# A change to a kernel

A Trainium2 kernel in raw Bass. Each change is traced through the code before it is run; then its result is given, and at the end why.

## The inputs

From the reference program:

~~~python
kernel_name = 'mk_seq_postln_d1_jaxref_r8_3904c6'
_drawn_inputs = setup_inputs
def setup_inputs(seed: int=0):
    np.random.seed(seed)
    _w = jnp.asarray
    def _L0_attn_setup():
        import jax, jax.numpy as jnp
        import numpy as np
        D_MODEL, N_HEADS, BATCH, SEQ = (128, 16, 2, 256)
        def get_freqs(seq, n_dim):
            inv_freq = 1.0 / 10000.0 ** (jnp.arange(0, n_dim, 2, dtype=jnp.float32) / n_dim)
            pos = jnp.arange(seq, dtype=jnp.float32)
            return pos[:, None] * inv_freq[None, :]
        def rope(x, freq):
            cos = jnp.cos(freq)[None, :, None, :]
            sin = jnp.sin(freq)[None, :, None, :]
            x1, x2 = (x[..., ::2], x[..., 1::2])
            r1 = x1 * cos - x2 * sin
            r2 = x1 * sin + x2 * cos
            return jnp.stack([r1, r2], axis=-1).reshape(x.shape)
        key = jax.random.key(seed)
        ks = jax.random.split(key, 5)
        w_scale = 0.01
        return {'x': jax.random.normal(ks[0], (BATCH, SEQ, D_MODEL), dtype=jnp.float32), 'qw': jax.random.normal(ks[1], (D_MODEL, D_MODEL), dtype=jnp.float32) * w_scale, 'kw': jax.random.normal(ks[2], (D_MODEL, D_MODEL), dtype=jnp.float32) * w_scale, 'vw': jax.random.normal(ks[3], (D_MODEL, D_MODEL), dtype=jnp.float32) * w_scale, 'ow': jax.random.normal(ks[4], (D_MODEL, D_MODEL), dtype=jnp.float32) * w_scale}
    _L0_attn_in = _L0_attn_setup()
    def _L0_ffn_setup():
        import jax, jax.numpy as jnp
        import numpy as np
        B, S, D, F, E, K = (4, 256, 128, 512, 4, 2)
        key = jax.random.key(seed)
        k = jax.random.split(key, 6)
        x = jax.random.normal(k[0], (B, S, D), jnp.float32)
        router_w = jax.random.normal(k[1], (D, E), jnp.float32) * D ** (-0.5)
        router_b = jnp.zeros((E,), jnp.float32)
        w1 = jax.random.normal(k[2], (E, D, F), jnp.float32) * 0.02
        w3 = jax.random.normal(k[3], (E, D, F), jnp.float32) * 0.02
        w2 = jax.random.normal(k[4], (E, F, D), jnp.float32) * 0.02
        return {'x': x, 'router_w': router_w, 'router_b': router_b, 'w1': w1, 'w3': w3, 'w2': w2}
    _L0_ffn_in = _L0_ffn_setup()
    _d = {'L0_attn_x': _L0_attn_in['x'], 'L0_attn_qw': _L0_attn_in['qw'], 'L0_attn_kw': _L0_attn_in['kw'], 'L0_attn_vw': _L0_attn_in['vw'], 'L0_attn_ow': _L0_attn_in['ow'], 'L0_ffn_router_w': _L0_ffn_in['router_w'], 'L0_ffn_router_b': _L0_ffn_in['router_b'], 'L0_ffn_w1': _L0_ffn_in['w1'], 'L0_ffn_w3': _L0_ffn_in['w3'], 'L0_ffn_w2': _L0_ffn_in['w2']}
    _x0 = _d['L0_attn_x']
    _d['L0_attn_x'] = jax.random.normal(jax.random.fold_in(jax.random.key(seed), 1), (2, 1024, 128), dtype=_x0.dtype)
    del _x0
    return _d
def setup_inputs(seed=0):
    import zlib
    import numpy as np
    out = dict(_drawn_inputs(seed))
    spreads = {'L0_ffn_router_b': (0.0, 0.8)}
    factors = {'L0_attn_qw': 8.0,
     'L0_attn_kw': 8.0,
     'L0_attn_vw': 8.0,
     'L0_attn_ow': 8.0,
     'L0_ffn_router_w': 8.0,
     'L0_ffn_w1': 6.408,
     'L0_ffn_w3': 6.392,
     'L0_ffn_w2': 6.372}
    for name, (base, spread) in spreads.items():
        noise = np.random.default_rng([zlib.crc32(name.encode()), seed]).standard_normal(out[name].shape)
        drawn = base * np.exp(spread * noise) if base else spread * noise
        out[name] = jnp.asarray(drawn.astype(out[name].dtype))
    for name, factor in factors.items():
        out[name] = (out[name] * factor).astype(out[name].dtype)
    return out
~~~

## The kernel

This version passes the check below. Parts that the changes do not touch are left out, as marked.

~~~python
from contextlib import ExitStack
import numpy as np
import concourse.bass as bass
from concourse import mybir
F32 = mybir.dt.float32
F32R = mybir.dt.float32r
BF16 = mybir.dt.bfloat16
ALU = mybir.AluOpType
ACT = mybir.ActivationFunctionType
AX = mybir.AxisListType
P = 128
B, S, D = 2, 1024, 128
H = 16
DH = D // H
E, F = 4, 512
T = B * S
EPS = 1e-5
GH = 4
QD = P // GH
NG = H // GH
GROUPS = B * NG
CH = 512
NC = S // CH
CHUNKS = T // CH
TI = CH // P
NB = CH // QD
KT = S // P
QROWS = 3 * DH + 2
KROWS = 3 * DH
MASKED = -1e30
FT = F // P
UNITS = E * FT
S_UNITS = [(0, j, 0) for j in range(CH // QD)]
S_UNITS += [(1, j, half) for j in range(CH // QD, S // QD) for half in range(2)]
T_UNITS = [(c, kt, h) for c in range(NC) for kt in range(TI * (c + 1)) for h in range(GH)]
NS = len(S_UNITS)
NT = len(T_UNITS)
SEG_S = [sum(u[0] == c for u in S_UNITS) for c in range(NC)]
SEG_T = [sum(u[0] == c for u in T_UNITS) for c in range(NC)]
NPV = NT // GH
SB = 3
TB = 3
HB = 4
PB = 3
C_STEPS = 14
C_FROM, C_EVERY = 6, 3
PROJ_FIRST = 6
PROJ_AT = (4, 9, 13)
S_LATE, S_EARLY = 0, 4
MROWS_AT, NORM_AT, MROWS0_AT, NORM0_AT = 5, 12, 21, 27
def stage_plan(with_s, with_t):
    s_units = S_UNITS if with_s else []
    t_units = [(u, 0) for u in T_UNITS[GH:]] if with_t else []
    t_units += [(u, 1) for u in T_UNITS[:GH]] if with_s else []
    def s_work(units):
        return sum(60 + min(CH, QD * (j + 1) - half * CH) for _, j, half in units)
    def t_work(units):
        return sum(60 + CH - P * max(0, kt - TI * c) for (c, kt, _), _ in units)
    plan = []
    done_s = 0
    if not with_t:
        for unit in s_units:
            if done_s in PROJ_AT:
                plan.append(("P", PROJ_FIRST + PROJ_AT.index(done_s)))
            plan.append(("S", *unit))
            done_s += 1
            if done_s == SEG_S[0] + 5:
                plan.append(("MROWS", 0))
    for x, ((c, kt, h), ahead) in enumerate(t_units):
        at = T_UNITS.index((c, kt, h)) + NT * ahead
        plan.append(("T", c, kt, h, ahead))
        if not with_s and at >= C_FROM and (at - C_FROM) % C_EVERY == 0 and (at - C_FROM) // C_EVERY < C_STEPS:
            plan.append(("C", (at - C_FROM) // C_EVERY))
        part = min(1, t_work(t_units[S_LATE:x + 1]) / max(1, t_work(t_units[S_LATE:len(t_units) - S_EARLY])))
        while done_s < len(s_units) and s_work(s_units[:done_s + 1]) <= part * s_work(s_units):
            plan.append(("S", *s_units[done_s]))
            done_s += 1
        if h == GH - 1 and with_t:
            if kt >= 1:
                plan.append(("PV", c, kt - 1))
            else:
                before = NC - 1 if ahead else c - 1
                plan.append(("PV", before, TI * (before + 1) - 1))
                plan.append(("OCOPY", before))
        if with_t and at == MROWS_AT:
            plan.append(("MROWS", NC - 1))
        if with_t and at == NORM_AT:
            plan.append(("NORM", NC - 1))
        if with_s and with_t and at == MROWS0_AT:
            plan.append(("MROWS", 0))
        if with_t and at == NORM0_AT:
            plan.append(("NORM", 0))
    assert done_s == len(s_units)
    if not with_s:
        plan.append(("PV", NC - 1, KT - 1))
        plan.append(("OCOPY", NC - 1))
        plan.append(("NORM", NC - 1))
    plan.append(("END",))
    uses = iter(range(len(plan)))
    return [(*step, next(uses)) if step[0] in ("MROWS", "NORM") else step for step in plan]
PROLOGUE = stage_plan(True, False)
STEADY = stage_plan(True, True)
LAST = stage_plan(False, True)
SMALL_0 = sum(x[0] in ("MROWS", "NORM") for x in PROLOGUE)
SMALL = sum(x[0] in ("MROWS", "NORM") for x in STEADY)
PIECE = 3 * E * F // (GROUPS - 2)
assert NS % SB == 0 and NT % TB == 0 and NPV % PB == 0
W2_LAG = 3
EO_STEP = TR_STEP = FT + W2_LAG
Y_STEP = TR_STEP + 1
VAR_STEP = Y_STEP + UNITS - FT
RSTD_STEP = VAR_STEP + 1
Z_STEP = VAR_STEP + 3
HEAD = Z_STEP + 1 - UNITS
assert HEAD + C_STEPS <= HEAD + UNITS and Y_STEP + UNITS > Z_STEP
def transformer_block(nc, x_tok, x_feat, qw, kw, vw, ow, router_w, router_b, w_all,
                      cos_t, sin_t, ident_d, mask_d, tri_d, out):
    nc.disable_value_cache = True
    ctx = ExitStack()
    with ctx:
        def sb(name, shape, dt=F32):
            return ctx.enter_context(nc.sbuf_tensor(name, shape, dt))
        def sem(name):
            return ctx.enter_context(nc.semaphore(name))
        bank = [ctx.enter_context(nc.psum_tensor(f"bank{i}", [P, CH], F32)) for i in range(8)]
        s_bank, t_bank, o_bank, small_bank = bank[0:3], bank[3:6], bank[6], bank[7]
        q_dram = nc.dram_tensor("q_scratch", (B * H, QROWS, S), F32).ap()
        k_dram = nc.dram_tensor("k_scratch", (B * H, QD, S), F32).ap()
        cos_sb, sin_sb = sb("cos_sb", [P, S]), sb("sin_sb", [P, S])
        ident = sb("ident", [P, P])
        mask_f = sb("mask_f", [P, QD])
        ident_b, mask_b = sb("ident_b", [P, P], BF16), sb("mask_b", [P, QD], BF16)
        tri = sb("tri", [P, 2, E * E])
        wqk = sb("wqk", [P, 4, D])
        wv, wo = sb("wv", [P, D]), sb("wo", [P, D])
        rw, rb = sb("rw", [P, E]), sb("rb", [P, E])
        xT = sb("xT", [P, T])
        x_res = sb("x_res", [P, T // P, D])
        w_raw = sb("w_raw", [P, PIECE])
        w_hi, w_lo = sb("w_hi", [P, 3 * E * F], F32R), sb("w_lo", [P, 3 * E * F], F32R)
        by_cos, by_sin = sb("by_cos", [P, 2, CH]), sb("by_sin", [P, 2, CH])
        roped = sb("roped", [P, 2, CH])
        rope_hi, rope_lo = sb("rope_hi", [P, 2, CH]), sb("rope_lo", [P, 2, CH])
        q_op = [sb(f"q_op{u}", [P, S // QD, GH, QD], F32R) for u in range(2)]
        k_op = [sb(f"k_op{u}", [P, S], F32R) for u in range(2)]
        v_op = [sb(f"v_op{u}", [P, KT, GH, QD]) for u in range(2)]
        num = sb("num", [P, PB, GH, CH])
        maxima = sb("maxima", [P, 2, S // QD])
        neg_max = [sb(f"neg_max{c}", [P, 2 * CH // QD]) for c in range(NC)]
        max_rows = [sb(f"max_rows{c}", [2 * CH // QD, P]) for c in range(NC)]
        o_sb = [sb(f"o_sb{c}", [P, CH]) for c in range(NC)]
        rden = sb("rden", [P, TI, GH])
        merged = sb("merged", [P, GROUPS + 1, S // P, QD])
        v_tok = sb("v_tok", [P, T // P, D])
        mg_w, mg_t, x1_w, x1_tw = (sb(n, [P, CH]) for n in ("mg_w", "mg_t", "x1_w", "x1_tw"))
        resid = sb("resid", [P, CH])
        x1 = xT[:, :].rearrange("p (t d) -> p t d", d=D)
        flat = [q_op[u][:, :, :, :].rearrange("p j h q -> p (j h q)") for u in range(2)]
        x1_hi, x1_lo = flat[0][:, 0:T], flat[0][:, T:2 * T]
        stats, mv = sb("stats", [P, TI, 6]), sb("mv", [P, TI, 2])
        veps, rstd, minus_half = sb("veps", [P, TI]), sb("rstd", [P, TI]), sb("minus_half", [P, TI])
        logits = sb("logits", [P, TI, E])
        gt, ge = sb("gt", [P, TI, E, E]), sb("ge", [P, TI, E, E])
        rank, chosen = sb("rank", [P, TI, E]), sb("chosen", [P, TI, E])
        top, expd, gsum = sb("top", [P, TI]), sb("expd", [P, TI, E]), sb("gsum", [P, TI])
        gates = sb("gates", [P, T // P, E])
        hid_hi, hid_lo = (flat[1][:, i * HB * CH:(i + 1) * HB * CH].rearrange("p (n t) -> p n t", n=HB)
                          for i in range(2))
        hid, silu_sb, eo_sb = num[:, 0, :, :], num[:, 1, 0:2, :], num[:, 1, 2:4, :]
        y_sb, z_sb = (num[:, 2, i, :].rearrange("p (i d) -> p i d", i=TI) for i in range(2))
        ld_proj, ld_v, ld_tab, ld_res, ld_small = (sem(n) for n in (
            "ld_proj", "ld_v", "ld_tab", "ld_res", "ld_small"))
        ld_x = [sem(f"ld_x{ch}") for ch in range(CHUNKS)]
        ld_w = sem("ld_w")
        zeros_stored = sem("zeros_stored")
        ops_filled = sem("ops_filled")
        q_loaded = [[sem(f"q_loaded{u}{c}") for c in range(NC)] for u in range(2)]
        k_loaded = [[sem(f"k_loaded{u}{c}") for c in range(NC)] for u in range(2)]
        v_laid = [sem(f"v_laid{u}") for u in range(2)]
        rot_ready, proj_ready, turned, roped_ready, hi_ready, lo_ready = (sem(n) for n in (
            "rot_ready", "proj_ready", "turned", "roped_ready", "hi_ready", "lo_ready"))
        hilo_stored = [sem(f"hilo_stored{i}") for i in range(2)]
        v_proj, v_cleared, v_copied = (sem(n) for n in ("v_proj", "v_cleared", "v_copied"))
        s_ready, s_reduced = sem("s_ready"), sem("s_reduced")
        t_ready, t_exped = sem("t_ready"), sem("t_exped")
        masked, pv_done, o_copied = sem("masked"), sem("pv_done"), sem("o_copied")
        max_split, small_ready, small_read = sem("max_split"), sem("small_ready"), sem("small_read")
        rows_loaded = [sem(f"rows_loaded{c}") for c in range(NC)]
        dve_step, dve_turn, pool_turn = sem("dve_step"), sem("dve_turn"), sem("pool_turn")
        w_split, w_hi_done, small_cast = sem("w_split"), sem("w_hi_done"), sem("small_cast")
        c_mg, c_mgt, c_mgs, c_y, c_var, c_rstd, c_x1, c_x1t, c_hi, c_log, c_lo, c_exp, c_store, c_top = (
            sem(n) for n in ("c_mg", "c_mgt", "c_mgs", "c_y", "c_var", "c_rstd", "c_x1", "c_x1t",
                             "c_hi", "c_log", "c_lo", "c_exp", "c_store", "c_top"))
        c_done = sem("c_done")
        f_ab, f_silu, f_hid, f_hi, f_lo, f_eo, f_tr, f_y = (sem(n) for n in (
            "f_ab", "f_silu", "f_hid", "f_hi", "f_lo", "f_eo", "f_tr", "f_y"))
        f_w2 = sem("f_w2")
        c_step, f_step = sem("c_step"), sem("f_step")
        f_var, f_rstd, f_z = sem("f_var"), sem("f_rstd"), sem("f_z")
        out_stored = sem("out_stored")
        block = ctx.enter_context(nc.Block())
        @block.sync
        def _(sp):
            sp.sem_inc(out_stored, 16)
            for w, i in ((qw, 0), (kw, 2)):
                sp.dma_start(wqk[:, i, :], w).then_inc(ld_proj, 16)
            for ch in range(CHUNKS):
                sp.dma_start(xT[:, ch * CH:(ch + 1) * CH], x_feat[:, ch * CH:(ch + 1) * CH]).then_inc(ld_x[ch], 16)
                if ch == 0:
                    sp.dma_start(cos_sb[:, :], cos_t).then_inc(ld_tab, 16)
                    sp.dma_start(sin_sb[:, :], sin_t).then_inc(ld_tab, 16)
                    sp.dma_start(wv[:, :], vw).then_inc(ld_v, 16)
            for dst, src in ((ident[:, :], ident_d), (mask_f[:, :], mask_d)):
                sp.dma_start(dst, src).then_inc(ld_small, 16)
            sp.wait_ge(ops_filled, 1)
            sp.dma_start(q_dram[:, KROWS:QROWS, :],
                         flat[0][0:B * H * 2, 0:S].bitcast(F32))\
                .then_inc(zeros_stored, 16)
            sp.wait_ge(ops_filled, 2)
            for b in range(B):
                sp.dma_start(k_dram[b * H:(b + 1) * H, KROWS:QD, :], k_op[0][:, :].bitcast(F32))\
                    .then_inc(zeros_stored, 16)
            def load_q(n, u, c):
                for h in range(GH):
                    sp.dma_start(q_op[u][h * QD:h * QD + QROWS, c * NB:(c + 1) * NB, h, :].bitcast(F32),
                                 q_dram[bass.ds(n * GH + h, 1), :, c * CH:(c + 1) * CH]
                                 .rearrange("g r t -> (g r) t")).then_inc(q_loaded[u][c], 16)
            def load_k(n, u, c):
                sp.dma_start(k_op[u][:, c * CH:(c + 1) * CH].bitcast(F32),
                             k_dram[bass.ds(n * GH, GH), :, c * CH:(c + 1) * CH]
                             .rearrange("g r t -> (g r) t")).then_inc(k_loaded[u][c], 16)
            def store(n):
                ch, is_k = divmod(n, 2)
                b, c = divmod(ch, NC)
                cols = slice(c * CH, (c + 1) * CH)
                heads = slice(b * H, (b + 1) * H)
                dram = k_dram if is_k else q_dram
                hi_at, lo_at = ((0, 2), 1) if is_k else ((0, 1), 2)
                sp.wait_ge(hi_ready, n + 1)
                for r in hi_at:
                    sp.dma_start(dram[heads, r * DH:(r + 1) * DH, cols],
                                 rope_hi[:, n % 2, :])\
                        .then_inc(hilo_stored[n % 2], 16)
                sp.wait_ge(lo_ready, n + 1)
                sp.dma_start(dram[heads, lo_at * DH:(lo_at + 1) * DH, cols],
                             rope_lo[:, n % 2, :])\
                    .then_inc(hilo_stored[n % 2], 16)
            def stored(chunks):
                for i in range(2):
                    sp.wait_ge(hilo_stored[i], 3 * 16 * chunks)
# ... lines 251 to 324 left out
            def lay_v(g, b, u):
                pool.tensor_copy(v_op[u][:, :, :, 0:DH],
                                 v_tok[:, bass.ds(b * KT, KT), bass.ds(g * GH * DH, GH * DH)]
                                 .rearrange("p k (h d) -> p k h d", h=GH)).then_inc(v_laid[u], 1)
# ... lines 329 to 360 left out
            def between(ch, r, first=False):
                if r == 2:
                    pool.wait_ge(c_var, ch + 1)
                    pool.tensor_tensor(rstd[:, :], veps[:, :], minus_half[:, :], ALU.pow).then_inc(c_rstd, 1)
            def experts(ch, n):
                if 1 <= n <= UNITS:
                    m = n - 1
                    pool.wait_ge(f_hi, ch * UNITS + m + 1)
                    pool.wait_ge(f_w2, ch * UNITS + m + 1)
                    pool.tensor_tensor(hid_lo[:, m % HB, :], hid[:, m % HB, :], hid_hi[:, m % HB, :].bitcast(F32),
                                       ALU.subtract).then_inc(f_lo, 1)
                if n == RSTD_STEP:
                    pool.wait_ge(f_var, ch + 1)
                    pool.tensor_tensor(rstd[:, :], veps[:, :], minus_half[:, :], ALU.pow).then_inc(f_rstd, 1)
# ... lines 375 to 466 left out
            def experts_hi(ch, n):
                if 1 <= n <= UNITS:
                    m = n - 1
                    act.wait_ge(f_hid, ch * UNITS + m + 1 + 2)
                    act.wait_ge(f_w2, ch * UNITS + m + 1)
                    act.activation(hid_hi[:, m % HB, :], hid[:, m % HB, :], ACT.Copy).then_inc(f_hi, 1)
                if n >= EO_STEP and (n - EO_STEP) % FT == 0 and n < EO_STEP + UNITS:
                    e = (n - EO_STEP) // FT
                    act.wait_ge(f_w2, ch * UNITS + (FT * (e + 1) + HB))
                    act.wait_ge(f_tr, ch * E + e + 1)
                    act.activation(eo_sb[:, e % 2, :], bank[4 + e % 2][:, :], ACT.Copy).then_inc(f_eo, 1)
            def experts_silu(ch, n):
                if n < UNITS:
                    act.wait_ge(f_ab, ch * UNITS + n + 1)
                    act.wait_ge(f_hid, ch * UNITS + n + 1)
                    act.activation(silu_sb[:, n % 2, :], bank[2 * (n % 2)][:, :], ACT.Silu).then_inc(f_silu, 1)
# ... lines 483 to 500 left out
        def _(dve):
# ... lines 502 to 504 left out
            def step_done(ins, looped=None):
                steps[0] += 1
                ins.then_inc(dve_step, 1)
                dve.wait_ge(dve_step, steps[0])
# ... lines 509 to 517 left out
            def split_rope(n):
                dve.wait_ge(hi_ready, n + 1)
                if n >= 2:
                    dve.wait_ge(hilo_stored[n % 2], 3 * 16 * (n // 2))
                dve.tensor_tensor(rope_lo[:, n % 2, :].bitcast(F32R), roped[:, n % 2, :], rope_hi[:, n % 2, :],
                                  ALU.subtract).then_inc(lo_ready, 1)
# ... lines 524 to 599 left out
            def variance(src, step_sem, chain, var_sem):
                for i in range(TI):
                    dve.bn_stats(stats[:, i, :], src(i)).then_inc(step_sem, 1)
                for i in range(TI):
                    dve.wait_ge(step_sem, chain + (i + 1))
                    dve.sem_inc(dve_turn, 1)
                    dve.bn_aggr(mv[:, i, :], stats[:, i, :]).then_inc(step_sem, 1)
                dve.wait_ge(step_sem, chain + 2 * TI)
                dve.tensor_scalar(veps[:, :], mv[:, :, 1], EPS, None, ALU.add).then_inc(var_sem, 1)
            def normalise(src, dst, done_sem):
                for i in range(TI):
                    ins = dve.tensor_scalar(dst(i), src(i), mv[:, i, 0:1], rstd[:, i:i + 1], ALU.subtract, ALU.mult)
                ins.then_inc(done_sem, 1)
            def between(ch, r, first=False):
                C_CHAIN = 1 + 2 * TI + 11
                turns = bank[0] if first else bank[7]
                def then(ins, k):
                    ins.then_inc(c_step, 1)
                    dve.wait_ge(c_step, ch * C_CHAIN + k)
# ... lines 619 to 736 left out
                def once(semaphore, value, key):
                    if key not in seen:
                        seen.add(key)
                        pe.wait_ge(semaphore, value)
# ... lines 741 to 884 left out
def kernel(**inputs):
# ... lines 886 to 908 left out
    args = [nc.dram_tensor(f"in_{n}", a.shape, mybir.dt.from_np(a.dtype), kind="ExternalInput").ap()
            for n, a in arrays.items()]
    out = nc.dram_tensor("out_tokens", (T, D), F32, kind="ExternalOutput").ap()
# ... lines 912 to 915 left out
~~~

## The check

Each version is built for the chip and then run in the instruction-level simulator with its race detector on. The run must end, and the outputs must be finite and agree with the reference within bounds. A version can fail by a data race, a semaphore race, a deadlock, NaN or inf, wrong values, a read of memory that it has not written, or a refusal by the build. The simulator fills memory that was never written with NaN and refuses most reads of bytes that still belong to an earlier tile.

## Change 1, to the kernel above

~~~diff
--- before.py
+++ after.py
@@ -46,7 +46,7 @@
 C_FROM, C_EVERY = 6, 3
 PROJ_FIRST = 6
 PROJ_AT = (4, 9, 13)
-S_LATE, S_EARLY = 0, 4
+S_LATE, S_EARLY = -2, 3
 MROWS_AT, NORM_AT, MROWS0_AT, NORM0_AT = 5, 12, 21, 27
 def stage_plan(with_s, with_t):
     s_units = S_UNITS if with_s else []
~~~

### Trace

1. The diff has one hunk: `S_LATE, S_EARLY = 0, 4` becomes `-2, 3`. Both names are read only in `part = min(1, t_work(t_units[S_LATE:x + 1]) / max(1, t_work(t_units[S_LATE:len(t_units) - S_EARLY])))`. This alters where S steps fall in the plans, so it touches the order of work on `s_bank`, `maxima`, `neg_max`, `max_rows` and their semaphores. No shape, operand or allocation changes.

2. Sizes. NC = 2, TI = 4, GH = 4. `T_UNITS` has 16 entries for c = 0 and 32 for c = 1, so NT = 48. `S_UNITS` has 16 entries for c = 0, then 16·2 = 32 for c = 1, so NS = 48. `SEG_S` = [16, 32].

3. PROLOGUE, `stage_plan(True, False)`: does the new slice lose S steps? The loop under `if not with_t:` emits all 48 S units before any T, with `("MROWS", 0)` after 16 + 5 = 21 of them. `done_s` is already 48 when the T loop starts, so `while done_s < len(s_units)` never runs. The prologue is unchanged.

4. LAST, `stage_plan(False, True)`: `s_units` is empty and 44 T units remain. The denominator slice `t_units[-2:41]` is empty, and `max(1, 0)` = 1 avoids a division by zero. No S step is placed, so this plan is unchanged.

5. STEADY: `t_units = T_UNITS[4:]` plus four units with ahead = 1, 48 in all. Python reads a start of -2 as index 46. The denominator slice is `t_units[46:45]`, which is empty, so the denominator is 1. The numerator slice `t_units[46:x + 1]` is empty for every x ≤ 45.
   - x = 0: part = 0. The first S unit costs 60 + 32 = 92, and 92 <= 0 is false. Nothing is emitted.
   - x = 17: part = 0, still no S.
   - x = 45: slice [46:46], part = 0.
   - x = 46: one unit, (0, 0, 2), work 60 + 512 = 572, part = min(1, 572) = 1. All 48 S units are emitted here.
   - x = 47: the last ahead T unit.

   `assert done_s == len(s_units)` holds, so plan construction does not refuse it.

6. What did the old constants give? The denominator was `t_units[0:44]`: 4·(444+316+188) + 4·(5·572+948) = 3792 + 15232 = 19024. At x = 17 the numerator was 3792 + 6·572 = 7224, part about 0.38. Total S work is 5312 + 9152 + 5312 = 19776, so about 7510 was allowed: all 16 chunk-0 units (5312) and six more (2088). Thus 22 S units stood before at = 21, close to the prologue's 21.

7. Now MROWS. `if with_s and with_t and at == MROWS0_AT` appends `("MROWS", 0)` at at = 21, which is x = 17. In the prologue the same step follows S units of the group being prepared, so it delivers that group's chunk-0 maxima. In STEADY none of the next group's S units has been emitted by x = 17; they come 29 T units later. Could MROWS 0 mean the current group? Its current T units for c = 0 ended at at = 15, before 21, and the first ahead units need chunk-0 rows. It therefore serves the next group.

8. The ahead T units at x = 44, 45 and 46 also precede the S block. `load_q` brings `QROWS = 3 * DH + 2` rows, two beyond the rope rows, and the names `neg_max`, `max_rows` and `rows_loaded` indicate that the negative maxima fill those two. So these T units depend on a result computed from S units queued later.

9. Does this end as a hang? The names give the chain: `s_ready` from S on the TensorE queue, `s_reduced` and `max_split` from VectorE, then MROWS signalling `small_ready`, then `rows_loaded`, then T. The Trainium skill states that matmuls start and complete in program order. If MROWS or an ahead T unit waits for the next group's count, TensorE stops at x = 17 or x = 44 and never reaches the S units that would supply it: a cycle. The body of `stage` and `split_max`, which holds those waits, is left out.

10. Correction to step 9's certainty: if the omitted waits were derived from plan position instead of per-group totals, the early MROWS would take old `maxima`, and the failure would be stale rows, a race or wrong values. A shift in softmax is partly forgiving, so a finite result could not be excluded on that path. Totals such as `NS` and `SEG_S` and count semaphores favour the per-group reading.

11. Other places: MROWS for NC - 1 at at = 5 uses S units of the preceding stage, which still all precede it. NORM, PV and OCOPY positions depend on `at`, `kt` and `h` only. Space is unaffected.

12. Weighing: the certain fact is that consumers of the next group's chunk-0 maxima now precede every producer in one in-order queue. The forecast is a deadlock, with a race or wrong values as the lesser alternative.

Verdict before the run: it deadlocks (chance of passing: 4 in 100).

### Result

The version deadlocked.

~~~text
DeadlockException: Deadlock detected!
simulate(): machine quiescent with 7 timeline(s) still parked — deadlock:
  Core 0: DVE waits for PE, PE waits for DVE.
  The program has branches, so an instruction said to be still to come may never run.
  Core 0: DVE is stuck at I-3516 (TensorCopy, kernel.py:575): small_ready (Sem141) is 3 and must be >= 4. PE I-5941 (Matmult, kernel.py:793) adds 1 on each pass of its loop, and PE is stuck in that loop at I-10951; 15 more instructions would add to it.
  Core 0: PE is stuck at I-10951 (FusedRegOps, just before kernel.py:793): max_split (Sem140) is 2 and must be >= 3. DVE I-3714 (TensorScalarPtr, kernel.py:550) would add 1, but comes 41 instructions after I-3516, where DVE is stuck; 5 more instructions would add to it.
  Core 0: SP is stuck at I-223 (DMACopy, kernel.py:281): small_read (Sem142) is 3 and must be >= 4. DVE I-3488 (TensorCopy, kernel.py:575) adds 1 on each pass of its loop, and DVE is stuck in that loop at I-3516; 15 more instructions would add to it.
  Core 0: PL is stuck at I-666 (EventSemaphore, just before kernel.py:345): t_exped (Sem136) is 25 and must be >= 39. ACT I-1266 (Activation, kernel.py:428) adds 1 on each pass of its loop, and ACT is stuck in that loop at I-1453; 187 more instructions would add to it.
  Core 0: ACT is stuck at I-1453 (Activation, kernel.py:428): t_ready (Sem135) is 22 and must be >= 23. PE I-5920 (Matmult, kernel.py:769) adds 1 on each pass of its loop, and PE is stuck in that loop at I-10951; 187 more instructions would add to it.
~~~

## Trying a fix

Steps 5, 7 and 9 found it. PE, stopped before `kernel.py:793` with `max_split` at 2, needs 3; DVE's next `max_split` increment lies 41 instructions beyond its own wait, where `small_ready` is 3 and PE must supply 4. Clamping the wrapped slice start restores the order.

~~~diff
--- before.py
+++ after.py
@@ -72,5 +72,5 @@
         if not with_s and at >= C_FROM and (at - C_FROM) % C_EVERY == 0 and (at - C_FROM) // C_EVERY < C_STEPS:
             plan.append(("C", (at - C_FROM) // C_EVERY))
-        part = min(1, t_work(t_units[S_LATE:x + 1]) / max(1, t_work(t_units[S_LATE:len(t_units) - S_EARLY])))
+        part = min(1, t_work(t_units[max(0, S_LATE):x + 1]) / max(1, t_work(t_units[max(0, S_LATE):len(t_units) - S_EARLY])))
         while done_s < len(s_units) and s_work(s_units[:done_s + 1]) <= part * s_work(s_units):
             plan.append(("S", *s_units[done_s]))
~~~

Both constants stay at -2 and 3. The denominator becomes 19024 + 572 = 19596. At x = 17 the allowance is 7224 / 19596 of 19776, about 7290, which covers 21 S units (7244), the prologue's count before `("MROWS", 0)`. All 48 stand by x = 44. The margin shrinks from 22 units to 21, and one S unit may now follow an ahead T unit; left-out waits could object, though likely they count per group. Chance of passing: 88 in 100.

The patched version passed the check.

The pass confirms that chunk 0's S units before `("MROWS", 0)` cure the wait cycle; the patched version was not run on a chip. No wait is added; only the place of the S steps in the plan changes. The head start is given up: -2 now acts as 0, and only `S_EARLY = 3` takes effect. The forecast's "one S unit may now follow an ahead T unit" is off: x = 43 allows about 19199, which covers 46 units, so two follow x = 44. Its remark on left-out waits was a guess.

## Why change 1 failed

The rule: in one in-order queue, every producer has to be placed before a step that waits for it, directly or through another engine. It comes from the code and the message. Before the change, `S_LATE = 0` kept the slice start at the first T unit, so the share grew from x = 0. The Trainium skill lists unsatisfiable semaphore waits as a cause of hangs, so a chip would hang too (not run).

The trace in hindsight. The forecast of a deadlock was right. Step 5's empty slices and step 7's 29 T units between MROWS 0 and its producers decided it; of step 9's two stopping places, the first, x = 17, is the one in the message.

Step 6 slips if "22 S units stood before at = 21" is read as before that T step: 20 units (6672) precede it, since x = 16 allows about 6915. Two more follow it, so 22 precede MROWS 0, which is the comparison that matters.

Steps 8 to 10 rested on names and on the left-out `stage` and `split_max`. The result settles step 10's doubt: PE stopped to wait for a third `max_split`, so it did not go on with stale rows. The patched version shows that the two new constants can stand once the slice start cannot wrap.

To carry over. When constants that place work in a schedule change, evaluate the slices with the new values, negative starts included, and check for each step fixed at a T index, such as `MROWS0_AT`, that its producers are still emitted before it, in the steady plan or in the preceding stage.
